# A change to a kernel

A Trainium2 kernel in raw Bass for eight cores. Each change is traced through the code before it is run; then its result is given, and at the end why.

## The inputs

From the reference program:

~~~python
kernel_name = 'mk_prb_d1_jaxref_2048_725d24'
~~~

The reference program's inputs, by name, type and shape, before any split over the cores:

~~~text
L0_attn_x: float32 [2, 4096, 2048]
L0_attn_norm_w: float32 [2048]
L0_attn_wq: float32 [2048, 2048]
L0_attn_wk: float32 [2048, 2048]
L0_attn_wv: float32 [2048, 2048]
L0_attn_wo: float32 [2048, 2048]
L0_attn_qA: float32 [16, 2048]
L0_attn_qB: float32 [2048, 16]
L0_attn_kA: float32 [16, 2048]
L0_attn_kB: float32 [2048, 16]
L0_attn_vA: float32 [16, 2048]
L0_attn_vB: float32 [2048, 16]
L0_attn_oA: float32 [16, 2048]
L0_attn_oB: float32 [2048, 16]
L0_ffn_SU_ug: float32 [2048]
L0_ffn_SU_dp: float32 [8192]
L0_ffn_Wscale_ug: float32 [16384]
L0_ffn_Wscale_dp: float32 [2048]
L0_ffn_W_up: float32 [8192, 2048]
L0_ffn_W_gate: float32 [8192, 2048]
L0_ffn_W_down: float32 [2048, 8192]
~~~

## The kernel

This version passes the check below. Parts that the changes do not touch are left out, as marked.

~~~python
import numpy as np
import ml_dtypes
from contextlib import ExitStack
import concourse.bass as bass
import concourse.mybir as mybir
from concourse.bass_utils import run_bass_kernel_spmd
F32 = mybir.dt.float32
BF16 = mybir.dt.bfloat16
AF = mybir.ActivationFunctionType
ALU = mybir.AluOpType
BF_NP = ml_dtypes.bfloat16
D = 2048
NT = 16
NCORES = 8
NTILE = 12
NI = 128
def _popcount_mat():
    i = np.arange(128)
    a = i[:, None] & i[None, :]
    pc = np.zeros_like(a)
    v = a.copy()
    while v.any():
        pc += v & 1
        v >>= 1
    return pc
def _h128_bf16():
    return np.where(_popcount_mat() % 2 == 0, 1.0, -1.0).astype(BF_NP)
def _masks_bf16(gamma):
    NEG = np.float32(-1e30)
    a = np.arange(128)[:, None]
    j = np.arange(640)[None, :]
    std = (j >= a + 1) & (j <= a + 512)
    out = np.full((128, 3200), NEG, np.float32)
    for qt in range(5):
        m = std.copy()
        if gamma == 0 and qt < 4:
            m &= (j >= 512 - qt * 128)
        out[:, qt * 640:(qt + 1) * 640] = np.where(m, 0.0, NEG)
    return out.astype(BF_NP)
def _ropes_f32(gamma):
    half = 64
    theta = 1.0 / 10000.0 ** (np.arange(half, dtype=np.float64) / half)
    th = np.concatenate([theta, theta])[:, None]
    scale = 128.0 ** -0.25
    t = np.arange(gamma * 1024 - 512, gamma * 1024 + 1024, dtype=np.float64)[None, :]
    c = np.cos(th * t) * scale
    s = np.sin(th * t) * scale
# ... lines 48 to 52 left out
def _pack_cols(v, n):
    return np.ascontiguousarray(v.reshape(n, 128).T)
def _pack_loraA(qA, kA, vA):
    out = np.zeros((128, 16, 96), np.float32)
    for n, A in enumerate((qA, kA, vA)):
        out[:, :, 32 * n:32 * n + 16] = np.asarray(A, np.float32).T.reshape(16, 128, 16).transpose(1, 0, 2)
    return out.reshape(128, 1536)
def _pack_oA(oA):
    return np.ascontiguousarray(
        np.asarray(oA, np.float32).T.reshape(16, 128, 16).transpose(1, 0, 2).reshape(128, 256))
def _pack_loraB(qB, kB, vB, oB):
    return np.ascontiguousarray(np.concatenate(
        [np.asarray(m, np.float32).T for m in (qB, kB, vB, oB)], axis=1))
def _units():
    units, after = [], {}
    def put(i, *u):
        for x in u:
            after.setdefault(i, []).append(len(units))
            units.append(x)
# ... lines 72 to 85 left out
def _pair_ops(pairs, places, spares):
    at, made, fresh = list(range(places)), [0] * places, [True] * places
    spare = [(s, 0) for s in spares]
    ops, n, k = [], 0, 0
    while k < len(pairs):
# ... lines 91 to 95 left out
        for slot, a, b in block:
            sp, free = spare.pop(0)
            n += 1
            first = [t for t in (a, b) if fresh[t]]
            fresh[a] = fresh[b] = False
            ops.append((slot, "sub", sp, at[a], at[b], first, max(made[a], made[b], free)))
            subs.append((n, sp))
# ... lines 103 to 109 left out
def _x_plan():
    slots = [16 * g + j for g in (1, 2) for j in (3, 6, 7, 8, 9, 10, 11, 14)]
    pairs = [(a, a + (1 << s)) for s in range(4) for a in range(16) if not a >> s & 1]
    return [(slots[n // 2], a, b) for n, (a, b) in enumerate(pairs)]
# ... lines 114 to 134 left out
JSEQ = _z_plan()[1]
def build_nc():
    nc = bass.Bass("TRN2", target_bir_lowering=False)
    def din(name, shape, dt=F32):
        return nc.dram_tensor(name, shape, dt, kind="ExternalInput").ap()
# ... lines 140 to 148 left out
    out_d = nc.dram_tensor("out", [1024, D], F32, kind="ExternalOutput").ap()
    x1scr_d = nc.dram_tensor("x1scr", [128, 16384], BF16, kind="Internal").ap()
    accscr_d = nc.dram_tensor("accscr", [1024, D], F32, kind="Internal").ap()
    es = ExitStack()
    with es:
        def sb(name, shape, dt):
            return es.enter_context(nc.sbuf_tensor(name, shape, dt))[:]
        def sem(name):
            return es.enter_context(nc.semaphore(name))
        big = sb("big", [128, 65536], BF16)
        rx = sb("rx", [128, 17408], BF16)
        rw = sb("rw", [128, 16384], BF16)
        loraA_s = sb("loraA_s", [128, 1536], BF16)
        loraO_s = sb("loraO_s", [128, 256], BF16)
        h128_s = sb("h128_s", [128, 128], BF16)
        identb_s = sb("identb_s", [128, 128], BF16)
        identf_s = sb("identf_s", [128, 128], F32)
        onesf_s = sb("onesf_s", [128, 128], F32)
        vecs_s = sb("vecs_s", [128, 226], F32)
        wscup_su = sb("wscup_su", [128, 64], F32)
        sudp_n = sb("sudp_n", [128, 64], F32)
        stats_s = sb("stats", [128, 168], F32)
        smax_s = sb("smax", [128, 8], F32)
        gring = sb("gring", [128, 1536], BF16)
        zspare = sb("zspare", [128, 1024], BF16)
        pU_t = es.enter_context(nc.psum_tensor("pU", [128, 1536], F32))
        pL_t = es.enter_context(nc.psum_tensor("pL", [128, 1024], F32))
        pM_t = es.enter_context(nc.psum_tensor("pM", [128, 512], F32))
        pN_t = es.enter_context(nc.psum_tensor("pN", [128, 1024], F32))
        d_const, d_la, d_lb, d_rope, d_mask = (sem("d_const"), sem("d_la"), sem("d_lb"), sem("d_rope"),
                                               sem("d_mask"))
        d_x = [sem("d_x0"), sem("d_x1"), sem("d_x2")]
        d_w = [sem("d_w0"), sem("d_w1"), sem("d_w2"), sem("d_w3")]
        d_hx, d_lbo, d_x1st, d_x1a, d_x1b = (sem("d_hx"), sem("d_lbo"), sem("d_x1st"), sem("d_x1a"),
                                             sem("d_x1b"))
        d_xs = [sem("d_xs%d" % i) for i in range(16)]
        d_as0, d_as1, d_wsb = sem("d_as0"), sem("d_as1"), sem("d_wsb")
        d_al = [sem("d_al%d" % i) for i in range(8)]
        d_out = [sem("d_out%d" % i) for i in range(8)]
        t_tr, t_bc, t_un, t_fw = sem("t_tr"), sem("t_bc"), sem("t_un"), sem("t_fw")
        t_sc, t_pt, t_av = sem("t_sc"), sem("t_pt"), sem("t_av")
        t_s1o, t_o, t_r, t_h, t_dj, t_dw = (sem("t_s1o"), sem("t_o"), sem("t_r"), sem("t_h"), sem("t_dj"),
                                            sem("t_dw"))
        v_prep, v_su, v_bn, v_ag, v_rs, v_nm = (sem("v_prep"), sem("v_su"), sem("v_bn"), sem("v_ag"),
                                                sem("v_rs"), sem("v_nm"))
        v_qq, v_on, v_r2, v_dg, v_hev, v_tab = (sem("v_qq"), sem("v_on"), sem("v_r2"), sem("v_dg"),
                                                sem("v_hev"), sem("v_tab"))
        v_cos, v_sin, v_rope, v_fw, v_bf = (sem("v_cos"), sem("v_sin"), sem("v_rope"), sem("v_fw"),
                                            sem("v_bf"))
        v_mx, v_rc, v_nrm, v_oadd, v_z, v_pair = (sem("v_mx"), sem("v_rc"), sem("v_nrm"), sem("v_oadd"),
                                                  sem("v_z"), sem("v_pair"))
        v_de, v_dn = sem("v_de"), sem("v_dn")
        a_sd, a_sd2, a_x0, a_xn, a_s1, a_rot = (sem("a_sd"), sem("a_sd2"), sem("a_x0"), sem("a_xn"),
                                                sem("a_s1"), sem("a_rot"))
        a_vev, a_fw, a_exp, a_pt, a_ao = (sem("a_vev"), sem("a_fw"), sem("a_exp"), sem("a_pt"),
                                          sem("a_ao"))
        a_s1o, a_aff, a_g, a_zh = sem("a_s1o"), sem("a_aff"), sem("a_g"), sem("a_zh")
        block = es.enter_context(nc.Block())
        def at(byte, cols):
            return big[:, byte // 2: byte // 2 + cols]
        h_all = at(0, 24576).rearrange("p (f t) -> p f t", f=16)
        x0_all = at(98304, 16384).rearrange("p (f t) -> p f t", f=16)
        def h_tile(f, c0, w):
            return big[:, f * 1536 + c0: f * 1536 + c0 + w]
        def q_buf(g, hh, c0, w):
            return at(49152 + 16384 * (g % 2) + hh * 2048 + 2 * c0, w)
        def k_buf(g, hh, c0, w):
            return at(49152 + 16384 * (g % 2) + 4096 + hh * 3072 + 2 * c0, w)
        def v_buf(g, chunk, c0, w):
            return at(49152 + 16384 * (g % 2) + 10240 + chunk * 512 + 2 * c0, w)
        cos_s = at(81920, 3072).bitcast(F32)
        sin_s = at(88064, 3072).bitcast(F32)
        xstage = [at(65536, 4096).bitcast(F32), at(73728, 4096).bitcast(F32), rw[:, 12288:16384].bitcast(F32)]
        def ao_tile(hd, c0, w):
            if hd in (2, 3):
                return rx[:, 14336 + (hd - 2) * 1024 + c0: 14336 + (hd - 2) * 1024 + c0 + w]
            return at((94208 if hd < 2 else 90112) + hd * 2048 + 2 * c0, w)
        lbo_s = at(49152, 2048)
        s1o_s = at(53248, 1024)
        hx_s = at(55296, 4096)
        OSTAGE = ([122880, 126976] + [4096 * t for t in range(6)]
                  + [24576 + 4096 * t for t in range(6)] + [122880, 126976])
        ostage = [at(b, 2048).bitcast(F32) for b in OSTAGE]
        lb_s = rx[:, 0:2048]
        s1_s = rx[:, 2048:3584]
        def rot_buf(n):
            return rx[:, 3584 + (n % 4) * 512: 4096 + (n % 4) * 512]
        def suh(f):
            return rx[:, 5632 + f * 128: 5760 + f * 128]
        def xn_buf(i):
            return rx[:, 7680 + (i % 4) * 2048: 9728 + (i % 4) * 2048]
        masks_s = rx[:, 7680:10880]
        ebuf = [rx[:, 10880:11520], rx[:, 11520:12160]]
        atbuf = [rx[:, 12160:12800], rx[:, 12800:13440]]
        def x1_tile(f, c0, w):
            return rx[:, f * 1024 + c0: f * 1024 + c0 + w]
        wsb_s = rx[:, 0:4096].bitcast(F32)
        down_s = [rx[:, 4096 + t * 1024: 5120 + t * 1024].bitcast(F32) for t in range(8)]
        dtmp = [rx[:, 12288:13312].bitcast(F32), rx[:, 13312:14336].bitcast(F32)]
        diag = [gring[:, q * 256:(q + 1) * 256].bitcast(F32) for q in range(4)]
        def gbuf(n):
            return gring[:, (n % 3) * 512:(n % 3) * 512 + 512]
        xplace = [at(98304 + f * 2048, 1024) for f in range(16)] + [rx[:, 16384:17408], zspare]
        zplace = [at(m * 2048, 1024) for m in range(64)] + [rx[:, 16384:17408], zspare]
        def wslot(s, a, b):
            return rw[:, s * 4096 + a: s * 4096 + b]
        normw_v = vecs_s[:, 0:16]
        suug_v = vecs_s[:, 16:32]
        wscup_v = vecs_s[:, 32:96]
        wscg_v = vecs_s[:, 96:160]
        sudp_v = vecs_s[:, 160:224]
        eps_ln, eps_rms = vecs_s[:, 224:225], vecs_s[:, 225:226]
        def col(base, i, n=1):
            return stats_s[:, base + i: base + i + n]
        MV, SD, RSTD, NMR, QQ, ONEP, SD2, RS2, BN = 0, 24, 36, 48, 60, 72, 84, 96, 108
        def bank(b, lo=0, hi=512):
            if b < 3:
                return pU_t[:, b * 512 + lo: b * 512 + hi]
            if b < 5:
                return pL_t[:, (b - 3) * 512 + lo: (b - 3) * 512 + hi]
            if b == 5:
                return pM_t[:, lo:hi]
            return pN_t[:, (b - 6) * 512 + lo: (b - 6) * 512 + hi]
        lnp = [pL_t[:].bitcast(BF16), pN_t[:].bitcast(BF16)]
# ... lines 273 to 275 left out
        U, AFTER = _units()
        NU = len(U)
        IDX = {u: n for n, u in enumerate(U)}
        CNT, seen = {}, {"s1": 0, "qk": 0, "v": 0}
        for u in U:
            kd = "qk" if u[0] in "qk" else u[0]
            CNT[u] = seen[kd]
            seen[kd] += 1
        NU0 = NU - 112
        FWAFTER = {IDX[u]: fs for u, fs in (
            (("k", 0, 0, 2), (0, 1, 2)), (("k", 0, 1, 2), (3, 4, 5)), (("v", 0, 4, 0), (6, 7, 8)),
            (("v", 0, 5, 0), (9, 10, 11)), (("q", 0, 0, 1), (12, 13)), (("q", 0, 1, 1), (14, 15)))}
        def unit_tile(u):
            kind, g, a, b = u
            if kind == "k":
                return k_buf(g, a, b * 512, 512), b * 512
            return q_buf(g, a, b * 512, 512), 512 + b * 512
        def item(i):
            return i // 16, i % 16 // 8, i % 8
        def qk_need(i):
            g, hh, qt = item(i)
            us = [("q", g, hh, qt // 4)] + [("k", g, hh, s) for s in range(qt // 4, (qt * 128 + 639) // 512 + 1)]
            return max(CNT[u] for u in us) + 1
        def v_need(i):
            g, hh, qt = item(i)
            return max(2 * CNT["v", g, c // 2, 0] + c % 2 + 1 for c in range(qt, qt + 5))
        WL = [(kind, g) for g in range(8) for kind in "kvq"]
        WL += [("o", c) for c in range(8)]
        WL += [(kind, m) for m in range(32) for kind in "ug"]
        WL += [("d", c) for c in range(32)]
        WN = {w: n for n, w in enumerate(WL)}
        WSRC = {"q": wqT_d, "k": wkT_d, "v": wvT_d, "o": woT_d, "u": wupT_d, "g": wgT_d, "d": wdT_d}
        def consumed(w):
            kind, g = w
            if kind == "k":
                return t_un, IDX["k", g, 1, 2] + 1
            if kind == "v":
                return t_un, IDX["v", g, 5, 0] + 1
            if kind == "q":
                return t_un, IDX["q", g, 1, 1] + 1
            if kind == "o":
                return t_o, (8, 16, 40, 48)[g // 2]
            if kind == "u":
                return t_r, 8 * g + 7
            if kind == "g":
                return t_r, 8 * g + 8
            if g % 8 == 7:
                return t_dw, g + 1
            return t_dj, g // 8 * 7 + g % 8 + 1
        XOPS, XAT, XMADE = _pair_ops(_x_plan(), 16, [16, 17])
        ZOPS, ZAT, ZMADE = _pair_ops(_z_plan()[0], 64, [64, 65])
        LASTO = {(NU + n) % 3: n for n in range(45, 48)}
        def prog_sync(sy):
# ... lines 329 to 334 left out
            for i in range(1, NTILE):
# ... lines 336 to 339 left out
                if i == 2:
                    sy.dma_start(out=cos_s, in_=ropes_d[:, 0:1536]).then_inc(d_rope, 16)
                    sy.dma_start(out=sin_s, in_=ropes_d[:, 1536:3072]).then_inc(d_rope, 16)
            sy.wait_ge(t_tr, NTILE)
            sy.dma_start(out=masks_s, in_=masks_d).then_inc(d_mask, 16)
            for f in range(16):
# ... lines 346 to 348 left out
            for n in range(14):
                if n == 2:
                    sy.wait_ge(t_un, NU)
                t, c0 = n % 8, n // 8 * 1024
                sy.dma_start(out=ostage[n], in_=xs_d[512 + t * 128:640 + t * 128, c0:c0 + 1024]).then_inc(d_xs[n], 16)
            sy.wait_ge(t_av, NI)
            for f in range(14):
# ... lines 356 to 363 left out
            for t in range(8):
                if t == 7:
                    sy.wait_ge(t_o, 48)
                    for f in (14, 15):
                        sy.dma_start(out=x1_tile(f, 0, 1024),
                                     in_=x1scr_d[:, f * 1024:(f + 1) * 1024]).then_inc(d_x1b, 16)
                sy.wait_ge(v_oadd, 41 + t)
                sy.dma_start(out=accscr_d[t * 128:(t + 1) * 128, 1024:2048], in_=ostage[8 + t]).then_inc(d_as1, 16)
            sy.wait_ge(t_r, 256)
            sy.wait_ge(d_as1, 128)
            sy.dma_start(out=wsb_s, in_=wsd_d).then_inc(d_wsb, 16)
            for cc in range(4):
                for t in range(8):
                    if cc >= 1:
                        sy.wait_ge(d_out[t], 16 * cc)
                    sy.dma_start(out=down_s[t], in_=accscr_d[t * 128:(t + 1) * 128, cc * 512:(cc + 1) * 512]
                                 ).then_inc(d_al[t], 16)
                for t in range(8):
                    sy.wait_ge(v_dn, 8 * cc + t + 1)
                    sy.dma_start(out=out_d[t * 128:(t + 1) * 128, cc * 512:(cc + 1) * 512], in_=down_s[t]
                                 ).then_inc(d_out[t], 16)
            for t in range(8):
                sy.wait_ge(d_out[t], 64)
        def prog_gpsimd(gp):
            gp.dma_start(out=loraA_s, in_=loraA_d).then_inc(d_la, 16)
            gp.dma_start(out=loraO_s, in_=loraO_d).then_inc(d_la, 16)
            for n in range(3):
                gp.dma_start(out=lb_s[32 * n:32 * n + 16, :],
                             in_=loraB_d[:, n * 2048:(n + 1) * 2048]).then_inc(d_lb, 16)
            for n, w in enumerate(WL):
                kind, g = w
                if n == 0:
                    gp.wait_ge(d_x[0], 16)
                if n == 1:
                    gp.wait_ge(d_x[1], 32)
                if n == 2:
                    gp.wait_ge(d_x[0], 48)
                if n == 3:
                    gp.wait_ge(a_xn, NTILE)
                if n >= 4:
                    free, cnt = consumed(WL[n - 4])
                    gp.wait_ge(free, cnt)
                width = 3584 if kind == "o" else 4096
                gp.dma_start(out=wslot(n % 4, 0, width),
                             in_=WSRC[kind][g * 128:(g + 1) * 128, :]).then_inc(d_w[n % 4], 16)
                if w == ("o", 3):
                    gp.wait_ge(t_av, 112)
                    gp.dma_start(out=lbo_s[0:16, :], in_=loraB_d[:, 6144:8192]).then_inc(d_lbo, 16)
                    gp.dma_start(out=hx_s, in_=woX_d).then_inc(d_hx, 16)
        def prog_tensor(t):
            def weights(w):
                n = WN[w]
                t.wait_ge(d_w[n % 4], 16 * (n // 4 + 1))
                return n % 4
            def bank_free(n):
# ... lines 419 to 424 left out
                if u[0] == "s1":
                    t.wait_ge(a_s1, CNT[u] + 1)
                elif u[0] == "v":
                    t.wait_ge(a_vev, 2 * CNT[u] + 2)
                else:
                    t.wait_ge(v_cos, CNT[u] + 1)
            def unit(n, part, parts):
                u = U[n]
                kind, g, a, b = u
                bk = n % 3
                if part == 0:
                    bank_free(n)
                if kind == "s1":
                    t.wait_ge(d_la, 32)
                    t.wait_ge(v_hev, 8 * a + 8)
                    for f in range(16):
                        mm = t.matmul(bank(bk)[0:96, :], loraA_s[:, f * 96:(f + 1) * 96],
                                      h_tile(f, a * 512, 512), start=(f == 0), stop=(f == 15))
                    mm.then_inc(t_un, 1)
                    return
                s = WN[kind, g] % 4
                if part == 0:
                    weights((kind, g))
                    t.wait_ge(v_hev, 8 * (b + (kind == "q")) + 8 if kind != "v" else 4 * a + 4)
                if kind == "v":
                    lo, hi = 34 * part // parts, 34 * (part + 1) // parts
                    for e in range(lo, hi):
                        half, f = e // 17, e % 17
                        chunk = 2 * a + half
                        dst = bank(bk, half * 256, half * 256 + 256)
                        if f < 16:
                            t.matmul(dst, h_tile(f, chunk * 128, 128), wslot(s, f * 256, f * 256 + 256),
                                     start=(f == 0), stop=False)
                            continue
                        if half == 0:
                            t.wait_ge(d_lb, 48)
                            t.wait_ge(a_s1, chunk // 4 + 1)
                        mm = t.matmul(dst, s1_s[64:80, chunk * 128:chunk * 128 + 128],
                                      lb_s[64:80, g * 256:(g + 1) * 256], start=False, stop=True)
                        if half == 1:
                            mm.then_inc(t_un, 1)
                    return
                hc = b * 512 + (512 if kind == "q" else 0)
                lo, hi = 17 * part // parts, 17 * (part + 1) // parts
                for f in range(lo, hi):
                    if f < 16:
                        t.matmul(bank(bk), wslot(s, f * 256 + a * 128, f * 256 + a * 128 + 128),
                                 h_tile(f, hc, 512), start=(f == 0), stop=False)
                        continue
                    t.wait_ge(d_lb, 48)
                    t.wait_ge(a_s1, hc // 512 + 1)
                    r = 0 if kind == "q" else 32
                    hd = 2 * g + a
                    t.matmul(bank(bk), lb_s[r:r + 16, hd * 128:(hd + 1) * 128], s1_s[r:r + 16, hc:hc + 512],
                             start=False, stop=True).then_inc(t_un, 1)
            def scores(i):
                g, hh, qt = item(i)
                t.wait_ge(v_rope, qk_need(i))
                if i >= 1:
                    t.wait_ge(a_exp, i)
                else:
                    t.wait_ge(a_fw, 8)
                q = q_buf(g, hh, qt * 128, 128)
                t.matmul(pS[:, 0:512], q, k_buf(g, hh, qt * 128, 512), start=True, stop=True)
                t.matmul(pS[:, 512:640], q, k_buf(g, hh, qt * 128 + 512, 128),
                         start=True, stop=True).then_inc(t_sc, 1)
            def turn(i):
                t.wait_ge(v_nrm, i + 1)
                if i >= 1:
                    t.wait_ge(a_pt, i)
                else:
                    t.wait_ge(v_tab, 6)
                for c in range(5):
                    tr = t.transpose(pT[:, c * 128:(c + 1) * 128], ebuf[i % 2][:, c * 128:(c + 1) * 128],
                                     identb_s)
                tr.then_inc(t_pt, 1)
            def values(i):
                g, hh, qt = item(i)
# ... lines 503 to 509 left out
                for c in range(5):
                    mm = t.matmul(bank(6 + j % 2, lo, lo + 128), v_buf(g, qt + c, hh * 128, 128),
                                  atbuf[i % 2][:, c * 128:(c + 1) * 128], start=(c == 0), stop=(c == 4))
                mm.then_inc(t_av, 1)
            def out_heads(n, part, parts):
                c, tt = (0 if n < 16 else 2) + n % 16 // 8, n % 8
                bk = (NU + n) % 3
                if part == 0:
                    bank_free(NU + n)
# ... lines 519 to 522 left out
                lo, hi = 14 * part // parts, 14 * (part + 1) // parts
                for hd in range(lo, hi):
                    s = WN["o", 2 * c + hd // 7] % 4
                    mm = t.matmul(bank(bk), ao_tile(hd, tt * 128, 128),
                                  wslot(s, hd % 7 * 512, hd % 7 * 512 + 512),
                                  start=(hd == 0), stop=(n < 16 and hd == 13))
                    if n < 16 and hd == 13:
                        mm.then_inc(t_o, 1)
            def out_rest(n, c, tt, first):
                bk = (NU + n) % 3
                for hd in range(2):
                    t.matmul(bank(bk), ao_tile(14 + hd, tt * 128, 128),
                             hx_s[:, hd * 2048 + c * 512: hd * 2048 + c * 512 + 512],
                             start=(first and hd == 0), stop=False)
                t.matmul(bank(bk), s1o_s[0:16, tt * 128:(tt + 1) * 128], lbo_s[0:16, c * 512:(c + 1) * 512],
                         start=False, stop=True).then_inc(t_o, 1)
            def out_lora(half, lo, hi):
                dst = bank(6 if half == 0 else 3)[0:16, :]
                for hd in range(lo, hi):
                    mm = t.matmul(dst, loraO_s[:, hd * 16:(hd + 1) * 16], ao_tile(hd, half * 512, 512),
                                  start=(hd == 0), stop=(hd == 15))
                if hi == 16:
                    mm.then_inc(t_s1o, 1)
            t.wait_ge(d_const, 80)
            for i in range(NTILE):
# ... lines 548 to 552 left out
                for f in range(16):
                    tr = t.transpose(lnp[i % 2][:, f * 128:(f + 1) * 128], xn_buf(i)[:, f * 128:(f + 1) * 128],
                                     identb_s)
                tr.then_inc(t_tr, 1)
                if i % 4 == 3:
                    if i > 3:
                        t.wait_ge(v_tab, 2 * (i // 4))
                    for q in range(4):
                        t.wait_ge(v_dg, i - 3 + q + 1)
                        mm = t.matmul(bank(5, q * 128, q * 128 + 128), onesf_s, diag[q], start=True, stop=True)
                    mm.then_inc(t_bc, 1)
                for n in AFTER.get(i, []):
                    unit(n, 0, 1)
                    for f in FWAFTER.get(n, ()):
# ... lines 567 to 574 left out
                        for half in range(2):
                            mm = t.matmul(wide[f % 2][:, half * 512:half * 512 + 512], suh(f),
                                          xplace[f][:, half * 512:half * 512 + 512], start=True, stop=True)
                        mm.then_inc(t_fw, 1)
            for k in range(16, 144):
                i = k - 16
                scores(i)
                if k < 128:
                    unit(NU0 + k - 16, 0, 3)
                else:
                    out_heads(k - 128, 0, 3)
                if i >= 2:
                    values(i - 2)
                if k < 128:
                    unit(NU0 + k - 16, 1, 3)
                else:
                    out_heads(k - 128, 1, 3)
                if i >= 1:
                    turn(i - 1)
                if k < 128:
                    unit(NU0 + k - 16, 2, 3)
                else:
                    out_heads(k - 128, 2, 3)
            t.wait_ge(a_ao, 31)
# ... lines 599 to 607 left out
            for tt in range(8):
# ... lines 609 to 612 left out
                for c in range(2):
                    n = 16 + 2 * tt + c
                    bank_free(NU + n)
                    out_rest(n, c, tt, True)
            for n in range(32, 48):
                out_heads(n, 0, 1)
                out_rest(n, 2 + (n - 32) // 8, n % 8, False)
            def had(m):
                t.wait_ge(v_z, 2 * m + 2)
                if m >= 1:
                    t.wait_ge(a_zh, m)
                for half in range(2):
                    mm = t.matmul(bank(6 + half), h128_s, zplace[m][:, half * 512:half * 512 + 512],
                                  start=True, stop=True)
                mm.then_inc(t_h, 1)
            for m in range(64):
                for half in range(2):
                    for kd, kind in enumerate("ug"):
                        r = 4 * m + 2 * half + kd
                        s = weights((kind, m // 2))
                        if r < 3:
                            t.wait_ge(v_oadd, LASTO[r] + 1)
# ... lines 635 to 638 left out
                        for f in range(16):
# ... lines 640 to 644 left out
                            mm = t.matmul(bank(r % 6), wslot(s, c0, c0 + 128), x1_tile(f, half * 512, 512),
                                          start=(f == 0), stop=(f == 15))
                        mm.then_inc(t_r, 1)
                if m >= 1:
                    had(m - 1)
            had(63)
            t.wait_ge(a_g, 128)
            for cc in range(4):
                for sl in range(6):
                    s = weights(("d", cc * 8 + sl))
                    for jj in range(8):
# ... lines 656 to 658 left out
                        for tt in range(8):
# ... lines 660 to 663 left out
                            mm = t.matmul(bank(tt), zplace[ZAT[j]][:, tt * 128:(tt + 1) * 128],
                                          wslot(s, jj * 512, jj * 512 + 512),
                                          start=(sl == 0 and jj == 0), stop=False)
                    mm.then_inc(t_dj, 1)
                for tt in range(8):
                    for sl in (6, 7):
                        s = weights(("d", cc * 8 + sl))
                        for jj in range(8):
# ... lines 672 to 677 left out
                            if tt == 7 and sl == 6 and jj == 7:
                                mm.then_inc(t_dj, 1)
                    mm.then_inc(t_dw, 1)
        def prog_vector(v):
            v.wait_ge(d_const, 80)
            v.tensor_scalar(sudp_n, sudp_v, float(1.0 / np.sqrt(8192.0)), None, op0=ALU.mult).then_inc(v_prep, 1)
            for f in range(16):
                v.tensor_scalar(suh(f), h128_s, suug_v[:, f:f + 1], None, op0=ALU.mult).then_inc(v_su, 1)
            v.wait_ge(v_prep, 1)
            v.tensor_mul(wscup_su, wscup_v, sudp_n).then_inc(v_prep, 1)
            def unit_out(u):
# ... lines 689 to 698 left out
                v.wait_ge(a_rot, 2 * n + 2)
                v.tensor_mul(dst, bank(IDX[u] % 3), cos_s[:, tc:tc + 512]).then_inc(v_cos, 1)
                v.tensor_mul(rot_buf(n), rot_buf(n), sin_s[:, tc:tc + 512]).then_inc(v_sin, 1)
                v.wait_ge(v_cos, n + 1)
                v.wait_ge(v_sin, n + 1)
                v.tensor_add(dst, dst, rot_buf(n)).then_inc(v_rope, 1)
            def tables(s):
                v.wait_ge(d_rope, 32)
                v.wait_ge(t_bc, s + 1)
                for tab in (cos_s, sin_s):
                    c = tab[:, s * 512:(s + 1) * 512]
                    v.tensor_mul(c, c, bank(5)).then_inc(v_tab, 1)
            def h_out(i):
                v.wait_ge(t_tr, i + 1)
                src = lnp[i % 2].rearrange("p (f t) -> p f t", f=16)
                for half in range(2):
                    f0 = 8 * half
                    if half == 1 and i >= 4:
                        v.wait_ge(a_x0, 2 * (i - 4) + 1)
                    v.tensor_tensor(h_all[:, f0:f0 + 8, i * 128:(i + 1) * 128], src[:, f0:f0 + 8, :],
                                    normw_v[:, f0:f0 + 8].unsqueeze(2).to_broadcast([128, 8, 128]),
                                    op=ALU.mult).then_inc(v_hev, 1)
            for i in range(NTILE + 1):
# ... lines 722 to 733 left out
                if i < NTILE:
# ... lines 735 to 740 left out
                    v.tensor_scalar(col(QQ, i), col(MV, 2 * i + 1), col(RSTD, i), col(RSTD, i),
                                    op0=ALU.mult, op1=ALU.mult).then_inc(v_qq, 1)
                    v.tensor_scalar(col(ONEP, i), col(RSTD, i), 1.0, None, op0=ALU.add).then_inc(v_on, 1)
                    if i % 4 == 3:
                        s = i // 4
# ... lines 746 to 750 left out
                        for q in range(4):
                            v.tensor_scalar(diag[q], identf_s, col(RS2, 4 * s + q), None,
                                            op0=ALU.mult).then_inc(v_dg, 1)
                if i >= 4 and i % 4 == 0:
                    tables(i // 4 - 1)
                for n in AFTER.get(i - 1, []):
                    unit_out(U[n])
                    for f in FWAFTER.get(n, ()):
                        if f % 2 == 1:
                            v.wait_ge(t_fw, f + 1)
                            v.tensor_scalar(xplace[f], wide[1], float(1.0 / np.sqrt(2048.0)), None,
                                            op0=ALU.mult).then_inc(v_fw, 1)
            for k in range(16, 145):
# ... lines 764 to 775 left out
                if k >= 129:
# ... lines 777 to 780 left out
                    v.wait_ge(t_o, n + 1)
                    dst = ostage[tt][:, c * 512:(c + 1) * 512]
                    v.tensor_add(dst, dst, bank((NU + n) % 3)).then_inc(v_oadd, 1)
                if i < NI:
                    v.wait_ge(a_exp, i + 1)
                    v.reciprocal(smax_s[:, 4 + i % 2: 5 + i % 2], smax_s[:, 2 + i % 2: 3 + i % 2]).then_inc(v_rc, 1)
                    v.wait_ge(v_rc, i + 1)
                    v.tensor_scalar(ebuf[i % 2], ebuf[i % 2], smax_s[:, 4 + i % 2: 5 + i % 2], None,
                                    op0=ALU.mult).then_inc(v_nrm, 1)
                for slot, op, o, x, y, first, done in XOPS:
                    if slot != k:
                        continue
                    for f in first:
                        v.wait_ge(v_fw if f % 2 else a_fw, f // 2 + 1)
                    if done:
                        v.wait_ge(v_bf, done)
                    if op == "sub":
                        v.tensor_sub(xplace[o], xplace[x], xplace[y]).then_inc(v_bf, 1)
                    else:
                        v.tensor_add(xplace[o], xplace[x], xplace[y]).then_inc(v_bf, 1)
            for n in range(16, 48):
                if n < 32:
                    c, tt = n % 2, (n - 16) // 2
                    v.wait_ge(v_oadd, c * 8 + tt + 1)
                    dst = ostage[tt][:, c * 512:(c + 1) * 512]
                else:
                    c, tt = (n - 32) // 8, n % 8
                    if c == 0:
                        v.wait_ge(a_aff, 8 + tt + 1)
                    dst = ostage[8 + tt][:, c * 512:(c + 1) * 512]
                v.wait_ge(t_o, n + 1)
                v.tensor_add(dst, dst, bank((NU + n) % 3)).then_inc(v_oadd, 1)
            def pair(op, o, x, y, first, done):
                for m in first:
                    v.wait_ge(a_zh, m + 1)
                if done:
                    v.wait_ge(v_pair, done)
                if op == "sub":
                    v.tensor_sub(zplace[o], zplace[x], zplace[y]).then_inc(v_pair, 1)
                else:
                    v.tensor_add(zplace[o], zplace[x], zplace[y]).then_inc(v_pair, 1)
            v.wait_ge(v_prep, 2)
            v.wait_ge(d_as0, 128)
            v.wait_ge(d_as1, 128)
            for m in range(64):
                for half in range(2):
                    n = 2 * m + half
                    v.wait_ge(t_r, 2 * n + 1)
                    v.wait_ge(a_g, n + 1)
                    v.scalar_tensor_tensor(zplace[m][:, half * 512:half * 512 + 512], bank(2 * n % 6),
                                           wscup_su[:, m:m + 1], gbuf(n), op0=ALU.mult,
                                           op1=ALU.mult).then_inc(v_z, 1)
                for slot, op, o, x, y, first, done in ZOPS:
                    if slot == m:
                        pair(op, o, x, y, first, done)
            for slot, op, o, x, y, first, done in ZOPS:
                if slot == 64:
                    pair(op, o, x, y, first, done)
            v.wait_ge(d_wsb, 16)
            for cc in range(4):
                for tt in range(8):
                    n = 8 * cc + tt
                    v.wait_ge(t_dw, n + 1)
                    if n >= 2:
                        v.wait_ge(v_dn, n - 1)
                    v.tensor_mul(dtmp[n % 2], bank(tt), wsb_s[:, cc * 512:(cc + 1) * 512]).then_inc(v_de, 1)
                    v.wait_ge(v_de, n + 1)
                    v.wait_ge(d_al[tt], 16 * (cc + 1))
                    v.tensor_add(down_s[tt], down_s[tt], dtmp[n % 2]).then_inc(v_dn, 1)
        def prog_scalar(s):
            s.wait_ge(d_const, 80)
            def unit_out(u):
                n, bk = CNT[u], IDX[u] % 3
                s.wait_ge(t_un, IDX[u] + 1)
                if u[0] == "s1":
                    s.mul(s1_s[0:96, u[2] * 512:(u[2] + 1) * 512], bank(bk)[0:96, :], 1.0 / 16.0).then_inc(a_s1, 1)
                elif u[0] == "v":
                    if n % 6 == 0 and u[1] >= 2:
                        s.wait_ge(t_av, 16 * (u[1] - 1))
                    for half in range(2):
                        chunk = 2 * u[2] + half
                        s.wait_ge(v_r2, chunk // 4 + 1)
                        s.activation(v_buf(u[1], chunk, 0, 256), bank(bk, half * 256, half * 256 + 256), AF.Copy,
                                     scale=col(RS2, chunk)).then_inc(a_vev, 1)
                else:
                    if n >= 4:
                        s.wait_ge(v_rope, n - 3)
                    r = rot_buf(n)
                    s.copy(r[0:64, :], bank(bk)[64:128, :]).then_inc(a_rot, 1)
                    s.copy(r[64:128, :], bank(bk)[0:64, :]).then_inc(a_rot, 1)
            def affine(n):
                t = 4 + n % 8
                s.wait_ge(d_xs[n], 16)
                s.wait_ge(v_on, t + 1)
                s.activation(ostage[n], ostage[n], AF.Identity, bias=col(NMR, t),
                             scale=col(ONEP, t)).then_inc(a_aff, 1)
            def turned(i):
                s.wait_ge(t_pt, i + 1)
                if i >= 2:
                    s.wait_ge(t_av, i - 1)
                s.copy(atbuf[i % 2], pT).then_inc(a_pt, 1)
            def heads_out(j):
                s.wait_ge(t_av, 4 * j + 4)
                if j == 8:
                    s.wait_ge(d_x1st, 256)
                s.copy(ao_tile(j // 2, j % 2 * 512, 512), bank(6 + j % 2)).then_inc(a_ao, 1)
            for i in range(NTILE + 1):
                if i < NTILE:
                    s.wait_ge(v_ag, i + 1)
                    s.activation(col(SD, i), col(MV, 2 * i + 1), AF.Sqrt, bias=eps_ln).then_inc(a_sd, 1)
                if i >= 5:
                    s.wait_ge(t_tr, i)
                    src = lnp[(i - 1) % 2].rearrange("p (f t) -> p f t", f=16)
                    s.copy(x0_all[:, 8:16, (i - 5) * 128:(i - 4) * 128], src[:, 8:16, :]).then_inc(a_x0, 1)
                    s.wait_ge(v_hev, 2 * i - 1)
                    s.copy(x0_all[:, 0:8, (i - 5) * 128:(i - 4) * 128], src[:, 0:8, :]).then_inc(a_x0, 1)
                if i < NTILE:
                    if i % 4 == 3:
                        s.wait_ge(v_qq, i + 1)
                        s.activation(col(SD2, i - 3, 4), col(QQ, i - 3, 4), AF.Sqrt, bias=eps_rms).then_inc(a_sd2, 1)
                    s.wait_ge(v_nm, i + 1)
                    s.wait_ge(d_x[i % 3], 16 * (i // 3 + 1))
                    if i >= 4:
                        s.wait_ge(t_tr, i - 3)
                    s.activation(xn_buf(i), xstage[i % 3], AF.Identity, bias=col(NMR, i),
                                 scale=col(RSTD, i)).then_inc(a_xn, 1)
                for n in AFTER.get(i - 1, []):
                    unit_out(U[n])
                    for f in FWAFTER.get(n, ()):
                        if f % 2 == 0:
                            s.wait_ge(t_fw, f + 1)
                            s.mul(xplace[f], wide[0], float(1.0 / np.sqrt(2048.0))).then_inc(a_fw, 1)
            for k in range(16, 145):
                i = k - 16
                if 17 <= k <= 128:
                    unit_out(U[NU0 + k - 17])
                if i < NI:
                    s.wait_ge(v_mx, i + 1)
                    if i >= 2:
                        s.wait_ge(t_pt, i - 1)
                        s.wait_ge(v_rc, i - 1)
                    s.activation(ebuf[i % 2], pS, AF.Exp, bias=smax_s[:, i % 2: i % 2 + 1], scale=-1.0,
                                 accum_out=smax_s[:, 2 + i % 2: 3 + i % 2]).then_inc(a_exp, 1)
                if i >= 1:
                    turned(i - 1)
                if i >= 2 and (i - 2) % 4 == 3:
                    heads_out((i - 2) // 4)
                if 128 <= k < 142:
                    affine(k - 128)
            s.wait_ge(t_s1o, 1)
            s.mul(s1o_s[0:16, 0:512], bank(6)[0:16, :], 1.0 / 16.0).then_inc(a_s1o, 1)
            heads_out(31)
            s.wait_ge(t_s1o, 2)
            s.mul(s1o_s[0:16, 512:1024], bank(3)[0:16, :], 1.0 / 16.0).then_inc(a_s1o, 1)
            affine(14)
            affine(15)
            def zh(m):
                s.wait_ge(t_h, m + 1)
                s.copy(zplace[m], pN_t[:]).then_inc(a_zh, 1)
            for m in range(64):
                for half in range(2):
                    n = 2 * m + half
                    s.wait_ge(t_r, 2 * n + 2)
                    if n >= 3:
                        s.wait_ge(v_z, n - 2)
                    s.activation(gbuf(n), bank((2 * n + 1) % 6), AF.Silu,
                                 scale=wscg_v[:, m:m + 1]).then_inc(a_g, 1)
                if m >= 1:
# ... lines 949 to 957 left out
def _tile_proj(wT, ng, gw):
    d_in, n_out = wT.shape
    nc_ = d_in // 128
    return np.ascontiguousarray(
        wT.reshape(nc_, 128, ng, gw).transpose(2, 1, 0, 3).reshape(ng * 128, nc_ * gw))
def _tile_out(woT):
    w = woT.reshape(16, 128, 4, 512)
    lo = w[:14].reshape(2, 7, 128, 4, 512).transpose(3, 0, 2, 1, 4).reshape(8 * 128, 7 * 512)
    hi = w[14:].transpose(1, 0, 2, 3).reshape(128, 2 * 2048)
    return np.ascontiguousarray(lo), np.ascontiguousarray(hi)
def _tile_down(wT):
    arr = wT.reshape(64, 128, 4, 512)[JSEQ]
    return np.ascontiguousarray(
        arr.reshape(8, 8, 128, 4, 512).transpose(3, 0, 2, 1, 4).reshape(32 * 128, 8 * 512))
def make_in_maps(inputs):
# ... lines 973 to 993 left out
    wsd = np.ascontiguousarray(np.broadcast_to(
        np.asarray(inputs["L0_ffn_Wscale_dp"], np.float32)[None, :], (128, 2048)))
    h128 = _h128_bf16()
    identb = np.eye(128, dtype=BF_NP)
# ... lines 998 to 1015 left out
def kernel(**inputs):
    in_maps = make_in_maps(inputs)
    nc = build_nc()
    res = run_bass_kernel_spmd(nc, in_maps, core_ids=list(range(NCORES)))
    outs = [np.asarray(res.results[c]["out"], np.float32) for c in range(NCORES)]
    return np.stack([np.concatenate(outs[:4], axis=0),
                     np.concatenate(outs[4:], axis=0)])
~~~

## The check

Each version is built for the chip and then run in the instruction-level simulator with its race detector on. The run must end, and the outputs must be finite and agree with the reference within bounds. A version can fail by a data race, a semaphore race, a deadlock, NaN or inf, wrong values, a read of memory that it has not written, or a refusal by the build. The simulator fills memory that was never written with NaN and refuses most reads of bytes that still belong to an earlier tile.

## Change 1, to the kernel above

~~~diff
--- before.py
+++ after.py
@@ -171,6 +171,7 @@
         smax_s = sb("smax", [128, 8], F32)
         gring = sb("gring", [128, 1536], BF16)
         zspare = sb("zspare", [128, 1024], BF16)
+        s1x = sb("s1x", [128, 512], BF16)
         pU_t = es.enter_context(nc.psum_tensor("pU", [128, 1536], F32))
         pL_t = es.enter_context(nc.psum_tensor("pL", [128, 1024], F32))
         pM_t = es.enter_context(nc.psum_tensor("pM", [128, 512], F32))
@@ -202,7 +203,9 @@
                                                 sem("a_s1"), sem("a_rot"))
         a_vev, a_fw, a_exp, a_pt, a_ao = (sem("a_vev"), sem("a_fw"), sem("a_exp"), sem("a_pt"),
                                           sem("a_ao"))
+        a_s1p = sem("a_s1p")
         a_s1o, a_aff, a_g, a_zh = sem("a_s1o"), sem("a_aff"), sem("a_g"), sem("a_zh")
+        g_z = sem("g_z")
         block = es.enter_context(nc.Block())
         def at(byte, cols):
             return big[:, byte // 2: byte // 2 + cols]
@@ -230,13 +233,15 @@
                   + [24576 + 4096 * t for t in range(6)] + [122880, 126976])
         ostage = [at(b, 2048).bitcast(F32) for b in OSTAGE]
         lb_s = rx[:, 0:2048]
-        s1_s = rx[:, 2048:3584]
+        s1_k = [rx[:, 2048 + n * 512: 2560 + n * 512] for n in range(3)]
+        s1_v = [rx[:, 13824:14336], s1x, gring[:, 1024:1536]]
+        s1_q = [None, gring[:, 0:512], gring[:, 512:1024]]
         def rot_buf(n):
             return rx[:, 3584 + (n % 4) * 512: 4096 + (n % 4) * 512]
         def suh(f):
             return rx[:, 5632 + f * 128: 5760 + f * 128]
         def xn_buf(i):
-            return rx[:, 7680 + (i % 4) * 2048: 9728 + (i % 4) * 2048]
+            return rx[:, 7680 + (i % 3) * 2048: 9728 + (i % 3) * 2048]
         masks_s = rx[:, 7680:10880]
         ebuf = [rx[:, 10880:11520], rx[:, 11520:12160]]
         atbuf = [rx[:, 12160:12800], rx[:, 12800:13440]]
@@ -245,7 +250,7 @@
         wsb_s = rx[:, 0:4096].bitcast(F32)
         down_s = [rx[:, 4096 + t * 1024: 5120 + t * 1024].bitcast(F32) for t in range(8)]
         dtmp = [rx[:, 12288:13312].bitcast(F32), rx[:, 13312:14336].bitcast(F32)]
-        diag = [gring[:, q * 256:(q + 1) * 256].bitcast(F32) for q in range(4)]
+        diag = [zspare[:, q * 256:(q + 1) * 256].bitcast(F32) for q in range(4)]
         def gbuf(n):
             return gring[:, (n % 3) * 512:(n % 3) * 512 + 512]
         xplace = [at(98304 + f * 2048, 1024) for f in range(16)] + [rx[:, 16384:17408], zspare]
@@ -385,6 +390,10 @@
             for t in range(8):
                 sy.wait_ge(d_out[t], 64)
         def prog_gpsimd(gp):
+            gp.memset(lb_s, 0.0).then_inc(g_z, 1)
+            for x in s1_k + s1_v + s1_q[1:]:
+                gp.memset(x, 0.0).then_inc(g_z, 1)
+            gp.wait_ge(g_z, 9)
             gp.dma_start(out=loraA_s, in_=loraA_d).then_inc(d_la, 16)
             gp.dma_start(out=loraO_s, in_=loraO_d).then_inc(d_la, 16)
             for n in range(3):
@@ -459,8 +468,9 @@
                         if half == 0:
                             t.wait_ge(d_lb, 48)
                             t.wait_ge(a_s1, chunk // 4 + 1)
-                        mm = t.matmul(dst, s1_s[64:80, chunk * 128:chunk * 128 + 128],
-                                      lb_s[64:80, g * 256:(g + 1) * 256], start=False, stop=True)
+                        c0 = chunk % 4 * 128
+                        mm = t.matmul(dst, s1_v[chunk // 4][:, c0:c0 + 128], lb_s[:, g * 256:(g + 1) * 256],
+                                      start=False, stop=True)
                         if half == 1:
                             mm.then_inc(t_un, 1)
                     return
@@ -473,9 +483,9 @@
                         continue
                     t.wait_ge(d_lb, 48)
                     t.wait_ge(a_s1, hc // 512 + 1)
-                    r = 0 if kind == "q" else 32
                     hd = 2 * g + a
-                    t.matmul(bank(bk), lb_s[r:r + 16, hd * 128:(hd + 1) * 128], s1_s[r:r + 16, hc:hc + 512],
+                    t.matmul(bank(bk), lb_s[:, hd * 128:(hd + 1) * 128],
+                             (s1_q if kind == "q" else s1_k)[hc // 512],
                              start=False, stop=True).then_inc(t_un, 1)
             def scores(i):
                 g, hh, qt = item(i)
@@ -853,7 +863,13 @@
                 n, bk = CNT[u], IDX[u] % 3
                 s.wait_ge(t_un, IDX[u] + 1)
                 if u[0] == "s1":
-                    s.mul(s1_s[0:96, u[2] * 512:(u[2] + 1) * 512], bank(bk)[0:96, :], 1.0 / 16.0).then_inc(a_s1, 1)
+                    s.wait_ge(g_z, 9)
+                    sg = u[2]
+                    if sg >= 1:
+                        s.mul(s1_q[sg][0:16, :], bank(bk)[0:16, :], 1.0 / 16.0).then_inc(a_s1p, 1)
+                    s.mul(s1_v[sg][64:80, :], bank(bk)[64:80, :], 1.0 / 16.0).then_inc(a_s1p, 1)
+                    s.wait_ge(a_s1p, (1, 3, 5)[sg])
+                    s.mul(s1_k[sg][32:48, :], bank(bk)[32:48, :], 1.0 / 16.0).then_inc(a_s1, 1)
                 elif u[0] == "v":
                     if n % 6 == 0 and u[1] >= 2:
                         s.wait_ge(t_av, 16 * (u[1] - 1))
@@ -900,8 +916,8 @@
                         s.activation(col(SD2, i - 3, 4), col(QQ, i - 3, 4), AF.Sqrt, bias=eps_rms).then_inc(a_sd2, 1)
                     s.wait_ge(v_nm, i + 1)
                     s.wait_ge(d_x[i % 3], 16 * (i // 3 + 1))
-                    if i >= 4:
-                        s.wait_ge(t_tr, i - 3)
+                    if i >= 3:
+                        s.wait_ge(t_tr, i - 2)
                     s.activation(xn_buf(i), xstage[i % 3], AF.Identity, bias=col(NMR, i),
                                  scale=col(RSTD, i)).then_inc(a_xn, 1)
                 for n in AFTER.get(i - 1, []):
~~~

### Trace

1. The diff in order.
- New SBUF tensor `s1x`, [128, 512] BF16.
- New semaphores `a_s1p` and `g_z`.
- `s1_s` (rx 2048:3584) is replaced by three lists. `s1_k` holds three blocks in rx 2048:3584. `s1_v` is rx 13824:14336, `s1x` and gring 1024:1536. `s1_q` is None, gring 0:512 and gring 512:1024.
- `xn_buf` goes from `i % 4` to `i % 3`, so it covers rx 7680:13824.
- `diag` moves from `gring` to `zspare`.
- GpSimd gains memsets of `lb_s` and eight s1 blocks, with `gp.wait_ge(g_z, 9)`.
- The LoRA matmuls of units v, q and k read all 128 rows instead of 16.
- The scalar s1 evacuation becomes two or three `s.mul`, with `g_z` and `a_s1p` waits.
- The scalar wait before `xn_buf` becomes `if i >= 3: s.wait_ge(t_tr, i - 2)`.

2. Does the space still fit? In bytes per partition: big 131072, rx 34816 (165888), rw 32768 (198656), loraA 3072 (201728), loraO 512 (202240), h128 and identb 512 (202752), identf and onesf 1024 (203776), vecs 904 (204680), wscup_su and sudp_n 512 (205192), stats 672 (205864), smax 32 (205896), gring 3072 (208968), zspare 2048 (211016), s1x 1024 (212040). The Trainium skill's SBUF page gives about 208 KiB usable, which is 212992. The margin is somewhat under 1,000 bytes, and padding `vecs_s` to 928 takes 24 of it. It fits, though tightly. The declared semaphores total about 107, of the 256 on the core, of which some are reserved.

3. Does `g_z` reach 9, and does it order everything? There is one increment for `lb_s`, then 3 for `s1_k`, 3 for `s1_v` and 2 for `s1_q[1:]`, which makes 9. The full total is waited for, so no subset can meet the wait. The `lb_s` DMAs to rows 0:16, 32:48 and 64:80 come after `gp.wait_ge(g_z, 9)`. The tensor engine reads `lb_s` after `t.wait_ge(d_lb, 48)`, which implies both the DMAs and the memsets. GpSimd writing SBUF by memset is legal. The memsets wait for nothing, so they add no cycle.

4. Do the memsets hit bytes that another engine uses early? The memset rx ranges are 0:2048, 2048:3584 and 13824:14336. Early rx writers are `suh` (5632:7680) and `xn_buf`, whose last slot ends at 7680 + 3·2048 = 13824. `rot_buf` is 3584:5632. `xstage` lies in `big` and `rw`. With the old ring of four, 13824 would have been inside slot 3; with three it is free. In `gring`, `diag` has left. No overlap remains.

5. The scalar evacuation. For sg=0, the v block is multiplied (a_s1p = 1), the wait is for 1, then k runs with `a_s1`. For sg=1, q and v bring `a_s1p` to 3 and the wait is for 3. For sg=2 it reaches 5 and the wait is for 5. Every earlier increment is needed for each value. Because the k multiply is issued after that wait and carries `a_s1`, `a_s1` = sg+1 means all the blocks of that segment have landed and all reads of the PSUM bank are over. `bank_free` uses `t.wait_ge(a_s1, CNT[u] + 1)`, so the bank is not reused too early. Partition starts are 0, 32 and 64, with the same partitions on source and destination. Rows 0:96 of the bank were written by the 96-column s1 matmul.

6. Are the memset rows ordered before the tensor engine's reads? Scalar waits `s.wait_ge(g_z, 9)` before its multiplies, and the LoRA matmul waits `a_s1`. The chain memset, `g_z`, scalar, `a_s1`, tensor covers the zero rows as well as the written ones.

7. Is the 128-row product the same number? `lb_s` holds qB on rows 0:16, kB on 32:48 and vB on 64:80, and zero elsewhere. `s1_k` is nonzero only on 32:48, `s1_v` only on 64:80 and `s1_q` only on 0:16. The cross terms are finite times zero. Indices: for q, `hc = b*512 + 512`, so `hc//512` is 1 or 2 and the None entry is never taken. For k it is 0, 1 or 2. For v, chunk 5 gives block 1, `c0` = 128; chunk 11 gives block 2, `c0` = 384, ending at 512. Shapes: k uses a stationary [128,128] with moving [128,512]; v uses [128,128] with [128,256]. Both match their bank slices.

8. The ring of three. At i=3, slot 0 was last read by transpose 0, done at t_tr = 1 = i−2. At i=6 the wait is 4, meaning transpose 3 is done, again slot 0. At i=11 the wait is 9, transpose 8, slot 2. The count is right. Could the tighter wait lock? At i=5 and later scalar has already waited `s.wait_ge(t_tr, i)`, which is stronger. At i=3 and i=4 it needs only transposes 0 and 1, whose inputs are already issued. The printed part of `prog_tensor` gives no unit that could stand before them, since s1 waits `v_hev` of at least 8 and so four tiles; `_units` itself is partly left out. `masks_s` is loaded after `t.wait_ge`'s counterpart on sync, `sy.wait_ge(t_tr, NTILE)`, so that overlap is covered.

9. `diag` in `zspare`. The block is 4·256 = 1024 columns, the full tensor. The tensor engine reads it for `t_bc`; the reuse waits between segments sit partly in left-out lines, and the names there are unchanged. The next use of `zspare` is as `xplace[17]`, at slot 19 or later. Vector ran `tables(2)` at i=12, which waits `t_bc` = 3, so the last `diag` read is complete. `zplace[65]` is later still.

10. Late reuse of the s1 blocks. `gring` is next written as `gbuf` by scalar after `t_r` of at least 2. The Trainium skill says matmuls start and complete in program order, and all qkv units precede the `t_r` matmuls, so their reads are over. rx 13824:14336 belongs later to `x1_tile(13)`, loaded after `sy.wait_ge(t_av, NI)`. The last units at k=127 are issued before the final value products, so that order holds too. `dtmp` comes after that.

11. Weighing. No fault was found on any schedule. The riskiest new access is the read of all 128 rows of `s1_v`, whose zero rows come from GpSimd; it is closed by `s.wait_ge(g_z, 9)` followed by `a_s1`. The remaining doubts are the narrow space margin and the left-out waits around `diag`. The forecast is that the version passes.

Verdict before the run: it passes the check (chance of passing: 88 in 100).

### Result

The version passed the check. It also gave the right result on a Trainium2 chip.

## Why change 1 passed

A near version failed with a data race:

~~~text
RaceCondition: Single-core race (core 0)
WRITE(rx) without proper synchronization with prior op WRITE(rx) which is Pool instruction #9, but this WRITE is only synchronized with Pool instructions through #4.
Prior Instruction I-323 :  PL Memset out=[dt.bfloat16@rx_set+13440:[[17408, 128], [1, 512]]] mode=Const constant=0  update:S[g_z]++1
Current Instruction I-18235 : ACT Activation out=[dt.bfloat16@rx_set+11776:[[17408, 128], [1, 2048]]] in=[dt.float32@rw_set+6144:[[8192, 128], [1, 2048]], dt.float32@stats_set+50:[[168, 128], [1, 1]], dt.float32@stats_set+38:[[168, 128], [1, 1]], 0] func=ActivationFunctionType.Identity  update:S[a_xn]++1
~~~

From that version to this one:

~~~diff
--- before.py
+++ after.py
@@ -235,5 +235,5 @@
         lb_s = rx[:, 0:2048]
         s1_k = [rx[:, 2048 + n * 512: 2560 + n * 512] for n in range(3)]
-        s1_v = [rx[:, 13440:13952], s1x, gring[:, 1024:1536]]
+        s1_v = [rx[:, 13824:14336], s1x, gring[:, 1024:1536]]
         s1_q = [None, gring[:, 0:512], gring[:, 512:1024]]
         def rot_buf(n):
@@ -242,5 +242,5 @@
             return rx[:, 5632 + f * 128: 5760 + f * 128]
         def xn_buf(i):
-            return rx[:, 7680 + (i % 4) * 2048: 9728 + (i % 4) * 2048]
+            return rx[:, 7680 + (i % 3) * 2048: 9728 + (i % 3) * 2048]
         masks_s = rx[:, 7680:10880]
         ebuf = [rx[:, 10880:11520], rx[:, 11520:12160]]
@@ -917,6 +917,6 @@
                     s.wait_ge(v_nm, i + 1)
                     s.wait_ge(d_x[i % 3], 16 * (i // 3 + 1))
-                    if i >= 4:
-                        s.wait_ge(t_tr, i - 3)
+                    if i >= 3:
+                        s.wait_ge(t_tr, i - 2)
                     s.activation(xn_buf(i), xstage[i % 3], AF.Identity, bias=col(NMR, i),
                                  scale=col(RSTD, i)).then_inc(a_xn, 1)
~~~

The place most easily broken is `s1_v[0]`. Its zero rows are set by a GpSimd memset, and it shares `rx` with `xn_buf`, which scalar fills early. Scalar's first `s.wait_ge(g_z, 9)` stands in the s1 branch of `unit_out`, and no printed wait orders the earlier `xn_buf` writes after the memsets. Only disjoint bytes separate the two. With `(i % 3)`, the last slot ends at 7680 + 3·2048 = 13824, exactly where `rx[:, 13824:14336]` begins.

The near version shows what that prevents. Its message names the memset at rx+13440 (512 columns) and the ACT write at rx+11776 (2048 columns). That is slot 2, ending at 13824, so 384 columns overlap. The operands stats+50 and stats+38 are `NMR` and `RSTD` for i = 2, before any s1 evacuation. Moving the block alone would not suffice: under `i % 4`, slot 3 is 13824:15872 (not run). Shrinking the ring alone leaves the slot 2 overlap (not run). The smaller ring in turn needs `t_tr` at `i - 2`, which is there.

The rule comes from the message and the code: two engines' writes to the same bytes need a semaphore between them. The chip result is reported separately and was right.

The trace in hindsight. Step 4 decided it: it set the memset ranges against `xn_buf`, found the end at 13824, and noted that slot 3 of the old ring would have held the block. Step 8 closed the shorter reuse wait. Step 11 names the 128-row read of `s1_v` as riskiest, though the byte boundary of step 4 is what the near version broke.

Step 9 left `diag` reuse to left-out lines, step 8 leaned on the partly hidden `_units`, and step 10 on the left-out body of the loop after `sy.wait_ge(t_av, NI)`. The pass settles these for the simulator, and shows that the 212040-byte total of step 2 builds.

To carry over. When a buffer that one engine zeroes at the start is placed beside a ring that another engine fills early, compute the end of every ring slot against the buffer's first column, and find the first wait by which the second engine sees the zeroing.
